# A change to a kernel

A Trainium2 kernel in raw Bass. Each change is traced through the code before it is run; then its result is given, and at the end why.

## The inputs

From the reference program:

~~~python
kernel_name = 'mk_gnn_ffn_d2_gnn_r32_4d0246'
~~~

The reference program's inputs, by name, type and shape:

~~~text
x: float32 [3125, 256]
src: int32 [53125]
dst: int32 [53125]
edge_attr_8: float32 [53125, 8]
edge_weight: float32 [53125]
L0_gnn_W1: float32 [256, 256]
L0_gnn_b1: float32 [256]
L0_gnn_W2: float32 [256, 256]
L0_gnn_b2: float32 [256]
L0_ffn_router_w: float32 [32, 256]
L0_ffn_router_b: float32 [32]
L0_ffn_W1: float32 [32, 256, 64]
L0_ffn_b1: float32 [32, 64]
L0_ffn_W2: float32 [32, 64, 256]
L0_ffn_b2: float32 [32, 256]
L1_gnn_Wq: float32 [256, 256]
L1_gnn_Wk: float32 [256, 256]
L1_gnn_Wv: float32 [256, 256]
L1_gnn_Wo: float32 [256, 256]
L1_ffn_Wg: float32 [8, 256]
L1_ffn_bg: float32 [8]
L1_ffn_W1: float32 [8, 1024, 256]
L1_ffn_b1: float32 [8, 1024]
L1_ffn_W2: float32 [8, 256, 1024]
L1_ffn_b2: float32 [8, 256]
~~~

## The kernel

This version passes the check below. Parts that the changes do not touch are left out, as marked.

~~~python
import concourse.bass as bass
from concourse import mybir
from contextlib import ExitStack, contextmanager
F32 = mybir.dt.float32
I32 = mybir.dt.int32
ALU = mybir.AluOpType
ACT = mybir.ActivationFunctionType
AX = mybir.AxisListType
ds = bass.ds
N, D = 3125, 256
P, NT = 125, 25
KC = D // 128
E = 53125
TE = 128
G = 2
BE = G * TE
NB = 208
ET = NB * G
STEPS = NB + NT - 1
TAB = 240
HALF = TAB // 2
NH, HD = 8, 32
CH = 16
CI = ET // CH
CE = CI * TE
# ... lines 26 to 35 left out
def free(q):
    return q + 1
def done(q, credits=SLOTS):
    return q + 1 + credits
SPENT = []
@contextmanager
def count(nc, name):
    sem = nc.alloc_semaphore(name)
    yield sem
    SPENT.append(sem)
# ... lines 46 to 48 left out
        def _(pool):
            nc.clear_and_free_semaphores(list(SPENT))
# ... lines 51 to 55 left out
def build_network(nc, t, out):
    ctx = ExitStack()
    with ctx:
# ... lines 59 to 62 left out
        s.mean, s.diff, s.m2, s.var, s.std, s.rstd = (
            ctx.enter_context(nc.sbuf_tensor(nm, [P, NT], F32)) for nm in ("mean", "diff", "m2", "var", "std", "rstd"))
# ... lines 65 to 67 left out
        s.col = ctx.enter_context(nc.sbuf_tensor("col", [128, 128], F32))
        s.step_src = ctx.enter_context(nc.sbuf_tensor("step_src", [128, TAB * G], I32))
        s.step_dst = ctx.enter_context(nc.sbuf_tensor("step_dst", [128, TAB * G], F32))
        s.step_srcf = ctx.enter_context(nc.sbuf_tensor("step_srcf", [128, TAB * G], F32))
        s.step_alt = ctx.enter_context(nc.sbuf_tensor("step_alt", [128, TAB * G], F32))
        s.below = ctx.enter_context(nc.sbuf_tensor("below", [128, 128], F32))
        s.zero = ctx.enter_context(nc.sbuf_tensor("zero", [128, SCAT * D // 256], F32))
        s.acc_zeroed = ctx.enter_context(nc.semaphore("acc_zeroed"))
        s.step_w = ctx.enter_context(nc.sbuf_tensor("step_w", [128, TAB * G], F32))
        s.step_node = ctx.enter_context(nc.sbuf_tensor("step_node", [1, TAB], I32))
        s.step_at = ctx.enter_context(nc.sbuf_tensor("step_at", [1, TAB], I32))
# ... lines 79 to 95 left out
        def _(sp):
            x_tiled = t["x"].rearrange("(n p) f -> p n f", p=P)
            for a, b in split_rows():
                sp.dma_start(s.x[a:b, :].rearrange("p (n f) -> p n f", f=D), x_tiled[a:b]).then_inc(s.x_loaded, 16)
            sp.wait_ge(zeros_ok, 1)
            for r in range(ACCS):
                flat = s.acc_dram[r].rearrange("x f -> (x f)").rearrange("(u p y) -> u p y", u=2, p=128)
                for u in range(2):
                    sp.dma_start(flat[u], s.zero[:, :]).then_inc(s.acc_zeroed, 16)
        @block.vector
        def _(dve):
            nc.vector.memset(s.zero[:, :], 0.0).then_inc(zeros_ok, 1)
        @block.gpsimd
        def _(pool):
            pool.memset(s.ident[:, :], 0.0).then_inc(zeroed, 1)
            pool.memset(s.ones[:, :], 1.0).then_inc(made, 1)
            pool.iota(s.col[:, :], [[1, 128]], base=0, channel_multiplier=0,
                      allow_small_or_imprecise_dtypes=True).then_inc(made, 1)
            pool.wait_ge(zeroed, 1)
            pool.affine_select(out=s.ident[:, :], in_=s.ident[:, :], compare_op=ALU.not_equal, fill=1.0,
                               base=0, pattern=[[-1, 128]], channel_multiplier=1).then_inc(made, 1)
            pool.memset(s.below[:, :], 1.0).then_inc(zeroed, 1)
            pool.wait_ge(zeroed, 2)
            pool.affine_select(out=s.below[:, :], in_=s.below[:, :], compare_op=ALU.is_gt, fill=0.0,
                               base=0, pattern=[[-1, 128]], channel_multiplier=1).then_inc(made, 1)
            pool.wait_ge(made, 4)
def step_table(nc, t, s):
    RB = NB // 2
    with ExitStack() as c:
        sb = lambda name, shape, dt=F32: c.enter_context(nc.sbuf_tensor(name, shape, dt))
        sem = lambda name: c.enter_context(count(nc, name))
# ... lines 127 to 147 left out
        loaded, made, link_s = sem("st_loaded"), sem("st_made"), sem("st_link")
        ends_ok, tr_ok, rows_ok, wide_ok, blk_ok = sem("st_e"), sem("st_t"), sem("st_r"), sem("st_w"), sem("st_b")
        gathered, fields_ok, tabs_tr, tabs_free = sem("st_g"), sem("st_f"), sem("st_tt"), sem("st_tf")
        nodes_tr, done, stored = sem("st_nt"), sem("st_d"), sem("st_so")
        stats_ok, scale_link, var_ok, std_ok, h_ok = (sem("st_" + nm) for nm in ("bn", "sl", "vr", "sd", "h"))
        block = c.enter_context(nc.Block())
        jobs = [(u, g, f) for u in range(2) for g in range(G) for f in range(3)]
        @block.sync
        def _(sp):
            sp.dma_start(dst_rows[:, :, :], t["dst_blocks"].rearrange("(u p) e -> p u e", p=RB)).then_inc(loaded, 16)
            sp.dma_start(blk_at[:, :], t["block_at"]).then_inc(loaded, 16)
            sp.wait_ge(fields_ok, 1)
            sp.dma_start(s.src_dram.rearrange("(u p) e -> p u e", p=HALF), f_src[:, :, :]).then_inc(stored, 16)
            sp.wait_ge(stored, 16)
        @block.gpsimd
        def _(pool):
# ... lines 164 to 172 left out
            for u in range(2):
                for buf, name in ((e_src, "src_blocks"), (e_dst, "dst_blocks"), (e_w, "w_blocks")):
                    pool.indirect_dma_start(buf[:, u, :], None, t[name],
                                            bass.IndirectOffsetOnAxis(blk_i[:, u:u + 1], 0)).then_inc(gathered, 16)
        @block.vector
        def _(dve):
            v = nc.vector
            n_link = [0]
            def link(ins):
                n_link[0] += 1
                ins.then_inc(link_s, 1)
                dve.wait_ge(link_s, n_link[0])
            dve.wait_ge(loaded, 32)
# ... lines 186 to 203 left out
            for u in range(2):
# ... lines 205 to 207 left out
                link(v.scalar_tensor_tensor(out=hit[:, u, 1, :], in0=blk[:, :], scalar=res[:, u, 1:2],
                                            in1=wide[:, 1, :], op0=ALU.is_equal, op1=ALU.mult,
                                            accum_out=res[:, u, 2:3]))
                link(v.scalar_tensor_tensor(out=hit[:, u, 2, :], in0=blk[:, :], scalar=res[:, u, 1:2],
                                            in1=blk_at[:, :], op0=ALU.is_equal, op1=ALU.mult,
                                            accum_out=res[:, u, 3:4]))
# ... lines 214 to 245 left out
            v.tensor_copy(s.step_src[:, :], s.step_srcf[:, :]).then_inc(done, 1)
            v.tensor_scalar(s.step_alt[:, :], s.step_srcf[:, :], -1.0, row_no[:, :], ALU.mult, ALU.add).then_inc(done, 1)
            dve.wait_ge(done, 4)
        @block.scalar
        def _(act):
            row_sqrt(nc, s, act, var_ok, std_ok)
# ... lines 252 to 276 left out
def row_scales(nc, s, dve, link_s, var_ok, std_ok):
    v = nc.vector
    n_link = [0]
    def link(ins):
        n_link[0] += 1
        ins.then_inc(link_s, 1)
        dve.wait_ge(link_s, n_link[0])
    st = s.stats[:, :].rearrange("p (n k) -> p k n", k=6)
    v.tensor_tensor(s.mean[:, :], st[:, 1, :], st[:, 4, :], ALU.add)
    v.tensor_tensor(s.diff[:, :], st[:, 1, :], st[:, 4, :], ALU.subtract)
    link(v.tensor_tensor(s.m2[:, :], st[:, 2, :], st[:, 5, :], ALU.add))
    v.tensor_scalar_mul(s.mean[:, :], s.mean[:, :], 0.5)
    link(v.tensor_tensor(s.diff[:, :], s.diff[:, :], s.diff[:, :], ALU.mult))
    link(v.tensor_scalar(s.diff[:, :], s.diff[:, :], 0.25, EPS, ALU.mult, ALU.add))
    v.scalar_tensor_tensor(out=s.var[:, :], in0=s.m2[:, :], scalar=1.0 / D, in1=s.diff[:, :],
                           op0=ALU.mult, op1=ALU.add).then_inc(var_ok, 1)
    dve.wait_ge(std_ok, 1)
    link(v.reciprocal(s.rstd[:, :], s.std[:, :]))
def row_sqrt(nc, s, act, var_ok, std_ok):
    act.wait_ge(var_ok, 1)
    nc.scalar.activation(s.std[:, :], s.var[:, :], ACT.Sqrt).then_inc(std_ok, 1)
def normalized(nc, s, out, n):
    return nc.vector.tensor_scalar(out, s.x[:, ds(n * D, D)], s.mean[:, ds(n, 1)], s.rstd[:, ds(n, 1)],
                                   ALU.subtract, ALU.mult)
def gnn0_scatter(nc, s):
    RING = 8
    BANKS = 4
    LOOPS = STEPS // RING
    HB = RING // 2
    with ExitStack() as c:
        sem = lambda name: c.enter_context(count(nc, "g0_" + name))
        sb = lambda name, shape, dt=F32: c.enter_context(nc.sbuf_tensor("g0_" + name, shape, dt))
# ... lines 309 to 315 stand in the diff
        join = sb("join", [P, SLOTS, BE])
# ... lines 317 to 366 stand in the diff
                                            same[:, k, g, :], start=True, stop=True)
                last.then_inc(joined, 1)
            def spreads(q, k):
                node = pe.value_load(s.step_node[0:1, ds(q, 1)], min_val=0, max_val=NT - 1)
                pe.wait_ge(copied, done(q))
                pe.wait_ge(msg_ok, free(q))
                for g in range(G):
                    last = nc.tensor.matmul(s.bank[2 + k % BANKS][:, g * D:(g + 1) * D],
                                            join[:, k % 2, g * TE:(g + 1) * TE], s.h[:, ds(node * D, D)],
                                            start=True, stop=True)
                last.then_inc(spread, 1)
            pe.sem_inc(joined, RING)
            pe.sem_inc(spread, SLOTS)
            joins(0, 0)
            with pe.Fori(0, LOOPS - 1) as j:
                for k in range(RING):
                    joins(j * RING + k + 1, (k + 1) % RING)
                    spreads(j * RING + k, k)
            for k in range(RING):
                if k < RING - 1:
                    joins(STEPS - RING + k + 1, k + 1)
                spreads(STEPS - RING + k, k)
        @block.scalar
        def _(act):
            def copies(q, k):
                act.wait_ge(joined, done(q, RING))
                act.wait_ge(spread, free(q))
                nc.scalar.copy(join[:, k % 2, :], s.bank[k % 2][0:P, 0:BE]).then_inc(copied, 1)
            def messages(q, k):
                act.wait_ge(spread, done(q))
                act.wait_ge(scattered, free(q))
                nc.scalar.copy(msg[:, k, :, :].rearrange("p g f -> p (g f)"),
                               s.bank[2 + k % BANKS][:, :]).then_inc(msg_ok, 1)
            act.sem_inc(copied, SLOTS)
            act.sem_inc(msg_ok, BANKS)
            copies(0, 0)
            with act.Fori(0, LOOPS - 1) as j:
                for k in range(RING):
                    copies(j * RING + k + 1, (k + 1) % RING)
                    messages(j * RING + k, k)
            for k in range(RING):
                if k < RING - 1:
                    copies(STEPS - RING + k + 1, k + 1)
                messages(STEPS - RING + k, k)
        @block.gpsimd
        def _(pool):
            LAG = ACCS // G
            def scatters(q, k, loop):
                if k >= LAG:
                    pool.wait_ge(landed[k - LAG], (loop + 1) * 16 * G)
                    pool.sem_inc(scattered, 1)
                elif not isinstance(loop, int):
# ... lines 419 to 424 stand in the diff
                    pool.indirect_dma_start(s.acc_dram[r],
                                            bass.IndirectOffsetOnAxis(to[:, k * G + g:k * G + g + 1], 0),
                                            msg[:, k, g, :], None, compute_op=ALU.add).then_inc(landed[k], 16)
            pool.sem_inc(scattered, RING)
            pool.wait_ge(s.acc_zeroed, 2 * ACCS * 16)
            for k in range(RING):
                scatters(k, k, 0)
            with pool.Fori(1, LOOPS) as j:
                for k in range(RING):
                    scatters(j * RING + k, k, j)
            for k in range(RING):
                pool.wait_ge(landed[k], LOOPS * 16 * G)
def gnn0_combine(nc, t, s):
    PAIRS = 4
    BODY = 2 * PAIRS
    with ExitStack() as c:
        sb = lambda name, shape, dt=F32: c.enter_context(nc.sbuf_tensor(name, shape, dt))
        sem = lambda name: c.enter_context(count(nc, name))
# ... lines 443 to 452 left out
        w_ok, mixed, turned, copied, multiplied, scaled, activated, paired, added, stats_ok, b_ok, biased, gate = (
            sem("gc_" + nm) for nm in ("w", "mix", "tr", "cp", "mm", "sc", "act", "pair", "add", "stats", "b", "bias", "gate"))
        block = c.enter_context(nc.Block())
        @block.sync
        def _(sp):
            for i, (wn, bn) in enumerate((("g0_w1", "g0_b1"), ("g0_w2", "g0_b2"))):
                sp.dma_start(w[i][:, :, :], t[wn].rearrange("(k p) f -> p k f", p=128)).then_inc(w_ok, 16)
                sp.dma_start(b[:, i, :], t[bn].to_broadcast([P, D])).then_inc(b_ok, 16)
            def loads(i, k, loop):
                sp.wait_ge(summed, i * 2 + 2)
                for r in range(ACCS):
                    rows = s.acc_dram[r][0:(NT + 1) * P, :].rearrange("(n p) f -> p n f", p=P)
                    for lo, hi in split_rows():
                        sp.dma_start(parts[lo:hi, k, r, :, :], rows[lo:hi, ds(i * 2, 2), :]).then_inc(parts_in[k], 16)
            stages(sp, (NT + 1) // 2, [(0, loads)], PAIRS)
            for k in range(PAIRS):
                sp.wait_ge(parts_in[k], len(range(k, (NT + 1) // 2, PAIRS)) * 2 * ACCS * 16)
        @block.vector
        def _(dve):
# ... lines 472 to 474 left out
            def mixes(q, k, loop):
                if k % 2 == 0:
                    dve.wait_ge(parts_in[k // 2], (loop + 1) * 2 * ACCS * 16)
                v.tensor_reduce(side[:, k % RING, :], parts[:, k // 2, :, k % 2, :].rearrange("p r f -> p f r"), AX.X,
                                ALU.add).then_inc(summed, 1)
                dve.wait_ge(summed, done(q, BODY))
                dve.wait_ge(turned, free(q))
                v.tensor_tensor(mix[:, k % RING, 0, :], s.h[:, ds(q * D, D)], side[:, k % RING, :], ALU.add)
                v.tensor_tensor(mix[:, k % RING, 1, :], s.h[:, ds(q * D, D)], side[:, k % RING, :],
                                ALU.mult).then_inc(mixed, 1)
            def biases(q, k, loop):
                dve.wait_ge(multiplied, done(q, RING))
                dve.wait_ge(added, free(q))
                v.tensor_tensor(flat(emb, k), s.bank[RING + k % RING][0:P, :], b[:, :, :].rearrange("p i f -> p (i f)"),
                                ALU.add).then_inc(biased, 1)
# ... lines 490 to 502 left out
        def _(pool):
            def adds(q, k, loop):
                pool.wait_ge(activated, done(q, RING))
                pool.sem_inc(gate, 1)
                pool.tensor_tensor(emb[:, k, 0, :], emb[:, k, 0, :], emb[:, k, 1, :], ALU.add).then_inc(paired, 1)
                pool.wait_ge(paired, q + 1)
                pool.sem_inc(gate, 1)
                pool.tensor_tensor(s.x[:, ds(q * D, D)], s.x[:, ds(q * D, D)], emb[:, k, 0, :],
                                   ALU.add).then_inc(added, 1)
            pool.sem_inc(added, RING)
            stages(pool, NT, [(0, adds)])
        @block.tensor
        def _(pe):
            def turns(q, k, loop):
                pe.wait_ge(mixed, q + 1)
                pe.wait_ge(copied, free(q))
# ... lines 519 to 522 left out
                last.then_inc(turned, 1)
            def products(q, k, loop):
                pe.wait_ge(copied, done(q, RING))
                pe.wait_ge(biased, free(q))
# ... lines 527 to 532 left out
            pe.sem_inc(turned, RING)
# ... lines 534 to 537 left out
        def _(act):
            def copies(q, k, loop):
                act.wait_ge(turned, done(q, RING))
                act.wait_ge(multiplied, free(q))
                nc.scalar.copy(mix_t[:, k, :, :, :].rearrange("p i c t -> p (i c t)"),
                               s.bank[k][:, 0:2 * KC * P]).then_inc(copied, 1)
            def scales(q, k, loop):
                act.wait_ge(biased, done(q, RING))
                act.wait_ge(activated, q + 1)
                nc.scalar.mul(low[:, k, :, :].rearrange("p i f -> p (i f)"), emb[:, k, :, :].rearrange("p i f -> p (i f)"),
                              0.01).then_inc(scaled, 1)
            act.sem_inc(copied, RING)
            stages(act, NT, [(2, copies), (0, scales)])
class Moe:
    def __init__(self, name, experts, hidden, top, rows, relu_out):
        self.name, self.experts, self.hidden, self.top, self.rows, self.relu_out = name, experts, hidden, top, rows, relu_out
# ... lines 554 to 556 left out
        self.ring = 4 if hidden > 128 else 8
# ... lines 558 to 563 left out
RING = 4
def stages(eng, tiles, parts, ring=RING):
    most = max(lead for lead, _ in parts)
    loops = (tiles - most) // ring
    def at(q, slot, loop):
        for lead, fn in parts:
            item = q + lead
            if not isinstance(q, int) or 0 <= item < tiles:
                k = slot + lead
                fn(item, k % ring, loop + k // ring)
    for q in range(-most, 0):
        for lead, fn in parts:
            if q + lead >= 0:
                fn(q + lead, (q + lead) % ring, (q + lead) // ring)
    with eng.Fori(0, loops) as j:
        for k in range(ring):
            at(j * ring + k, k, j)
    for q in range(loops * ring, tiles):
        at(q, q % ring, q // ring)
def moe(nc, t, s, m, out=None):
    rows = m.tiles * m.rows
    with ExitStack() as c:
        sb = lambda name, shape, dt=F32: c.enter_context(nc.sbuf_tensor(f"{m.name}_{name}", shape, dt))
        m.scores = sb("scores", [P, NT * m.experts])
        m.place = sb("place", [P, m.top, NT], I32)
        m.prob = sb("prob", [P, m.top, NT])
        m.expert = sb("expert", [1, m.tiles], I32)
        m.x_dram = nc.dram_tensor(f"{m.name}_x_dram", (rows, D), F32, kind="Internal").ap()
# ... lines 592 to 598 stand in the diff
    EX = m.experts
    with ExitStack() as c:
        sb = lambda name, shape, dt=F32: c.enter_context(nc.sbuf_tensor(f"{m.name}g_{name}", shape, dt))
        sem = lambda name: c.enter_context(count(nc, f"{m.name}g_{name}"))
        gate = sb("gate", [128, KC, EX])
        bias = sb("bias", [P, EX])
        h_slot = sb("hs", [P, RING, D])
        h_t = sb("hT", [128, RING, KC, 128])
        loaded, zeroed, h_in, h_kept, carry, turned, copied, scored, kept = (
            sem(nm) for nm in ("ld", "z", "h", "hk", "ca", "tr", "cp", "sc", "kp"))
        scale_link, var_ok, std_ok = (sem(nm) for nm in ("sl", "vr", "sd"))
        block = c.enter_context(nc.Block())
        flat = m.x_dram.rearrange("x f -> (x f)")
        piece = s.zero.shape[1]
        whole = m.tiles * m.rows * D // 128
        flat = flat.rearrange("(p y) -> p y", p=128)
        cuts = [(a, min(a + piece, whole)) for a in range(0, whole, piece)]
        @block.sync
        def _(sp):
            sp.dma_start(gate[:, :, :], t[m.name + "_gate"].rearrange("(k p) e -> p k e", p=128)).then_inc(loaded, 16)
            sp.dma_start(bias[:, :], t[m.name + "_gate_b"].to_broadcast([P, EX])).then_inc(loaded, 16)
            for a, b in cuts:
                sp.dma_start(flat[:, a:b], s.zero[:, 0:b - a]).then_inc(zeroed, 16)
            sp.wait_ge(zeroed, 16 * len(cuts))
        @block.tensor
        def _(pe):
            def turns(q, k, loop):
                pe.wait_ge(h_in, done(q, RING))
                pe.wait_ge(copied, free(q))
# ... lines 628 to 630 left out
                last.then_inc(turned, 1)
            def scores(q, k, loop):
                pe.wait_ge(copied, done(q, RING))
                pe.wait_ge(kept, free(q))
# ... lines 635 to 638 left out
            pe.sem_inc(turned, RING)
            pe.sem_inc(scored, RING)
            pe.wait_ge(loaded, 32)
            stages(pe, NT, [(2, turns), (0, scores)])
        @block.vector
        def _(dve):
            def takes(q, k, loop):
                dve.wait_ge(turned, free(q))
                dve.wait_ge(h_kept, free(q))
                normalized(nc, s, h_slot[:, k, :], q).then_inc(h_in, 1)
            def keeps(q, k, loop):
                dve.wait_ge(scored, done(q, RING))
                nc.vector.tensor_tensor(m.scores[:, ds(q * EX, EX)], s.bank[RING + k][0:P, 0:EX], bias[:, :],
                                        ALU.add).then_inc(kept, 1)
# ... lines 653 to 655 left out
            dve.wait_ge(loaded, 32)
# ... lines 657 to 659 left out
        def _(pool):
            def keeps(q, k, loop):
                pool.wait_ge(h_in, done(q, RING))
                pool.sem_inc(carry, 1)
                pool.tensor_copy(s.h[:, ds(q * D, D)], h_slot[:, k, :]).then_inc(h_kept, 1)
            pool.sem_inc(h_kept, RING)
            stages(pool, NT, [(0, keeps)])
            pool.wait_ge(h_kept, done(NT - 1, RING))
        @block.scalar
        def _(act):
            row_sqrt(nc, s, act, var_ok, std_ok)
            act.sem_inc(copied, RING)
            def copies(q, k, loop):
                act.wait_ge(turned, done(q, RING))
                act.wait_ge(scored, free(q))
                nc.scalar.copy(h_t[:, k, :, 0:P], s.bank[k][:, 0:KC * P].rearrange("p (k t) -> p k t", k=KC)
                               ).then_inc(copied, 1)
            stages(act, NT, [(0, copies)])
def choose(nc, s, m):
    EX, W = m.experts, NT * m.experts
    J = (N + m.rows - 1) // m.rows
    with ExitStack() as c:
        sb = lambda name, shape, dt=F32: c.enter_context(nc.sbuf_tensor(f"{m.name}c_{name}", shape, dt))
        sem = lambda name: c.enter_context(count(nc, f"{m.name}c_{name}"))
# ... lines 684 to 686 left out
        which = sb("which", [P, NT])
        cand = sb("cand", [P, W])
        one = sb("one", [P, m.top, W])
        any_ = sb("any", [P, W])
        before = sb("before", [P, P])
# ... lines 692 to 706 left out
        made, link_s, chosen, ranked, gap_ok, exp_ok = (sem(nm) for nm in ("md", "lk", "ch", "rk", "gp", "ex"))
        block = c.enter_context(nc.Block())
# ... lines 709 to 712 left out
        def _(pool):
            pool.iota(ex_no[:, :], [[0, NT], [1, EX]], base=0, channel_multiplier=0,
                      allow_small_or_imprecise_dtypes=True).then_inc(made, 1)
            pool.iota(steps_[:, :], [[m.rows, J]], base=0, channel_multiplier=0,
                      allow_small_or_imprecise_dtypes=True).then_inc(made, 1)
            pool.iota(tile_no[:, :], [[1, m.tiles]], base=0, channel_multiplier=0,
                      allow_small_or_imprecise_dtypes=True).then_inc(made, 1)
            pool.memset(all_[:, :], 1.0).then_inc(made, 1)
            pool.wait_ge(made, 4)
            pool.affine_select(out=before[:, :], in_=all_[:, :], compare_op=ALU.is_gt, fill=0.0,
                               base=0, pattern=[[1, P]], channel_multiplier=-1).then_inc(made, 1)
        @block.vector
        def _(dve):
            v = nc.vector
            n_link = [0]
            def link(ins):
                n_link[0] += 1
                ins.then_inc(link_s, 1)
# ... lines 731 to 763 left out
            for e in range(EX):
                ins = v.tensor_tensor_scan(run[:, e::EX], pos[:, e::EX], totals[:, e::EX], 0.0, ALU.mult, ALU.add)
            link(ins)
            counts = run[:, (NT - 1) * EX:NT * EX]
            link(v.tensor_tensor(over[:, :, :], counts.to_broadcast([P, EX, J]),
                                 steps_[:, :].unsqueeze(1).broadcast_to([P, EX, J]), ALU.is_gt))
            link(v.tensor_reduce(need[:, :], over[:, :, :], AX.X, ALU.add))
            link(v.tensor_tensor_scan(ends[:, :], pos[:, 0:EX], need[:, :], 0.0, ALU.mult, ALU.add))
# ... lines 772 to 774 left out
            link(v.tensor_tensor(pos[:, :], pos[:, :], in_tile[:, :], ALU.add))
            link(v.tensor_tensor(tiles_of(pos[:, :]), tiles_of(pos[:, :]),
                                 base[:, :].unsqueeze(1).broadcast_to([P, NT, EX]), ALU.add))
            for k in range(m.top):
                link(v.tensor_tensor(cand[:, :], pos[:, :], one[:, k, :], ALU.mult))
                link(v.tensor_reduce(place_f[:, k, :], tiles_of(cand[:, :]), AX.X, ALU.add))
            link(v.tensor_copy(m.place[:, :, :], place_f[:, :, :]))
            link(v.tensor_tensor(passed[:, :, :], tile_no[:, :].to_broadcast([1, m.tiles, EX]),
                                 ends[0:1, :].unsqueeze(1).broadcast_to([1, m.tiles, EX]), ALU.is_ge))
            link(v.tensor_reduce(whose[:, :], passed[:, :, :], AX.X, ALU.add))
            link(v.tensor_scalar_min(whose[:, :], whose[:, :], float(EX - 1)))
            link(v.tensor_copy(m.expert[:, :], whose[:, :]))
        @block.scalar
        def _(act):
            if m.top == 2:
                act.wait_ge(gap_ok, 1)
                nc.scalar.activation(gap[:, :], gap[:, :], ACT.Exp).then_inc(exp_ok, 1)
        @block.tensor
        def _(pe):
            pe.wait_ge(chosen, 1)
            for i, (a, b) in enumerate(cuts):
# ... lines 796 to 810 stand in the diff
    HBANKS = 4
    with ExitStack() as c:
        sb = lambda name, shape, dt=F32: c.enter_context(nc.sbuf_tensor(f"{m.name}e_{name}", shape, dt))
        sem = lambda name: c.enter_context(count(nc, f"{m.name}e_{name}"))
        x_in = sb("x", [128, m.ring, SUB, D])
        wts = sb("w", [128, m.ring, m.cols])
        w1 = wts[:, :, 0:KC * m.hidden].rearrange("p s (k h) -> p s k h", k=KC)
        w2 = wts[0:HR, :, m.at_w2:m.at_b1].rearrange("p s (b f) -> p s b f", b=HB)
        b1 = wts[0:HP, :, m.at_b1:m.cols]
        b2 = sb("b2", [128, m.ring, D]) if m.wide else None
        x_t = sb("xT", [128, SLOTS, KC, R])
        hid = sb("hid", [HR, SLOTS, HB, R])
# ... lines 823 to 846 stand in the diff
                pe.wait_ge(loaded[k], (loop + 1) * LOADS)
                pe.wait_ge(copied, free(q))
                for i in range(SUB):
                    for kc in range(KC):
                        last = nc.tensor.transpose(s.bank[k % 2][:, kc * R + i * 128:kc * R + (i + 1) * 128],
                                                   x_in[:, k, i, kc * 128:(kc + 1) * 128], s.ident[:, :])
                last.then_inc(turned, 1)
            def up(q, k, loop):
                pe.wait_ge(copied, done(q))
                for b in range(HB):
                    ps = s.bank[2 + (k * HB + b) % HBANKS][0:HP, 0:R]
                    pe.wait_ge(bent, free(q * HB + b))
                    for kc in range(KC):
                        last = nc.tensor.matmul(ps, w1[:, k, kc, b * HP:(b + 1) * HP], x_t[:, k % 2, kc, :],
                                                start=(kc == 0), stop=(kc == KC - 1))
                    last.then_inc(raised, 1)
            def down(q, k, loop):
                pe.wait_ge(y_ok, free(q) + m.ring - SLOTS)
                for i in range(SUB):
                    ps = s.bank[6 + k % 2][:, i * D:(i + 1) * D]
                    for b in range(HB):
                        if i == 0:
                            pe.wait_ge(bent, done(q * HB + b, HBANKS))
                        last = nc.tensor.matmul(ps, hid[:, k % 2, b, i * 128:(i + 1) * 128], w2[:, k, b, :],
                                                start=(b == 0), stop=(b == HB - 1))
                last.then_inc(lowered, 1)
            pe.sem_inc(turned, SLOTS)
            pe.sem_inc(raised, SLOTS * HB)
            pe.sem_inc(lowered, m.ring)
            if not m.wide:
                pe.wait_ge(ones_ok, 1)
            stages(pe, T, [(2, turns), (1, up), (0, down)], m.ring)
        @block.scalar
        def _(act):
            def bends(q, k, loop):
                act.wait_ge(lowered, free(q) + m.ring - SLOTS)
                for b in range(HB):
                    act.wait_ge(raised, done(q * HB + b, SLOTS * HB))
                    nc.scalar.activation(hid[0:HP, k % 2, b, :], s.bank[2 + (k * HB + b) % HBANKS][0:HP, 0:R], ACT.Relu,
                                         bias=b1[:, k, b:b + 1]).then_inc(bent, 1)
            def stores(q, k, loop):
                act.wait_ge(y_ok, done(q, m.ring))
                act.dma_start(y_tiles[:, ds(q * SUB, SUB), :], y[:, k, :, :]).then_inc(stored[k], 16)
            act.sem_inc(bent, HBANKS)
            stages(act, T, [(1, bends), (0, stores)], m.ring)
            for k in range(m.ring):
                act.wait_ge(stored[k], (T // m.ring + 1) * 16)
        @block.vector
        def _(dve):
            def copies(q, k, loop):
                dve.wait_ge(turned, done(q))
                dve.wait_ge(raised, (q + 1) * HB)
                nc.vector.tensor_copy(x_t[:, k % 2, :, :].rearrange("p k r -> p (k r)"),
                                      s.bank[k % 2][:, 0:KC * R]).then_inc(copied, 1)
            def results(q, k, loop):
                dve.wait_ge(lowered, done(q, m.ring))
                dve.wait_ge(stored[k], (loop + 1) * 16)
                flat, ps = y[:, k, :, :].rearrange("p i f -> p (i f)"), s.bank[6 + k % 2][:, 0:SUB * D]
                if m.relu_out:
                    nc.vector.tensor_scalar_max(flat, ps, 0.0).then_inc(y_ok, 1)
                else:
                    dve.wait_ge(loaded[k], (loop + 1) * LOADS)
                    nc.vector.tensor_tensor(y[:, k, :, :], ps.rearrange("p (i f) -> p i f", i=SUB),
                                            b2[:, k, :].unsqueeze(1).broadcast_to([128, SUB, D]), ALU.add
                                            ).then_inc(y_ok, 1)
            if not m.wide:
                nc.vector.memset(hid[HP:HR, :, :, :], 1.0).then_inc(ones_ok, 1)
            dve.sem_inc(copied, SLOTS)
            dve.sem_inc(y_ok, m.ring)
# ... lines 916 to 918 left out
def gather_back(nc, s, m, out=None):
    RING = 8
    jobs = [(n, k) for n in range(NT) for k in range(m.top)]
    with ExitStack() as c:
        back = c.enter_context(nc.sbuf_tensor(f"{m.name}b_back", [P, RING, D], F32))
# ... lines 924 to 927 left out
        block = c.enter_context(nc.Block())
        @block.gpsimd
        def _(pool):
            for i, (n, k) in enumerate(jobs):
                if i >= RING:
                    pool.wait_ge(added, i - RING + 1)
                pool.indirect_dma_start(back[:, i % RING, :], None, m.y_dram,
                                        bass.IndirectOffsetOnAxis(m.place[:, k, n:n + 1], 0)
                                        ).then_inc(arrived[i % RING], 16)
        @block.vector
        def _(dve):
            for i, (n, k) in enumerate(jobs):
# ... lines 940 to 943 left out
                if m.top == 1:
                    nc.vector.tensor_tensor(x, x, back[:, i % RING, :], ALU.add).then_inc(added, 1)
                else:
                    nc.vector.scalar_tensor_tensor(out=x, in0=back[:, i % RING, :], scalar=m.prob[:, k, n:n + 1],
                                                   in1=x, op0=ALU.mult, op1=ALU.add).then_inc(added, 1)
# ... lines 949 to 955 left out
        if out is not None:
            @block.sync
            def _(sp):
                rows = out.rearrange("(n p) f -> p n f", p=P)
                for n in range(0, NT, GT):
                    sp.wait_ge(added, (n + GT) * m.top)
                    for a, b in split_rows():
                        sp.dma_start(rows[a:b, n:n + GT], s.x[a:b, n * D:(n + GT) * D]
                                     .rearrange("p (n f) -> p n f", f=D)).then_inc(stored, 16)
                sp.wait_ge(stored, NT // GT * 32)
AD = D + NH
def attention(nc, t, s):
    with ExitStack() as c:
        sb = lambda name, shape, dt=F32: c.enter_context(nc.sbuf_tensor("at_" + name, shape, dt))
        s.logits = sb("logits", [128, ET * NH])
        s.acc = sb("acc", [P, NT * AD])
        with nc.sbuf_tensor("at_q", [P, NT * D], F32) as s.q:
# ... lines 973 to 977 left out
def project_qkv(nc, t, s):
    with ExitStack() as c:
        sb = lambda name, shape, dt=F32: c.enter_context(nc.sbuf_tensor("pq_" + name, shape, dt))
        sem = lambda name: c.enter_context(count(nc, "pq_" + name))
# ... lines 982 to 985 left out
        loaded, h_in, turned, copied, made, q_ok, kv_ok = (sem(nm) for nm in ("ld", "h", "tr", "cp", "mm", "q", "kv"))
        scale_link, var_ok, std_ok = (sem(nm) for nm in ("sl", "vr", "sd"))
        stored = [sem(f"st{k}") for k in range(RING)]
        block = c.enter_context(nc.Block())
        @block.tensor
        def _(pe):
            def turns(q, k, loop):
                pe.wait_ge(h_in, done(q, RING))
                pe.wait_ge(copied, free(q) + RING - SLOTS)
# ... lines 995 to 997 left out
                last.then_inc(turned, 1)
            def products(q, k, loop):
                pe.wait_ge(copied, done(q, RING))
                pe.wait_ge(q_ok, free(q))
                pe.wait_ge(kv_ok, free(q))
# ... lines 1003 to 1007 left out
            pe.sem_inc(turned, RING)
            pe.sem_inc(made, RING)
            pe.wait_ge(loaded, 16)
            stages(pe, NT, [(1, turns), (0, products)])
        @block.vector
        def _(dve):
            def takes(q, k, loop):
                dve.wait_ge(turned, free(q))
                normalized(nc, s, h_slot[:, k, :], q).then_inc(h_in, 1)
            def keeps(q, k, loop):
                dve.wait_ge(made, done(q, RING))
                nc.vector.tensor_scalar_mul(s.q[:, ds(q * D, D)], s.bank[2 + k % 2][0:P, 0:D], QSCALE).then_inc(q_ok, 1)
            row_scales(nc, s, dve, scale_link, var_ok, std_ok)
            dve.sem_inc(h_in, RING)
            dve.sem_inc(q_ok, SLOTS)
            stages(dve, NT, [(3, takes), (0, keeps)])
            dve.wait_ge(q_ok, done(NT - 1))
        @block.scalar
        def _(act):
            def copies(q, k, loop):
                act.wait_ge(turned, done(q, RING))
                act.wait_ge(made, free(q))
                nc.scalar.copy(h_t[:, k, :, :].rearrange("p k t -> p (k t)"),
                               s.bank[k % 2][:, 0:KC * P]).then_inc(copied, 1)
# ... lines 1032 to 1042 left out
        def _(sp):
            sp.dma_start(w[:, :, :], t["qkv_w"].rearrange("(k p) f -> p k f", p=128)).then_inc(loaded, 16)
            def stores(q, k, loop):
                sp.wait_ge(kv_ok, done(q))
                for a, b in split_rows():
                    sp.dma_start(s.kv_dram[ds(q * P + a, b - a), :], kv[a:b, k, :]).then_inc(stored[k], 16)
            stages(sp, NT, [(0, stores)])
            for k in range(RING):
                sp.wait_ge(stored[k], (len(range(k, NT, RING)) + 1) * 32)
def edge_logits(nc, t, s):
    RING = 8
    BANKS = 4
    LOOPS = STEPS // RING
    QS = 2
    QUARTERS = RING // QS
    EARLY = 6
    with ExitStack() as c:
        sem = lambda name: c.enter_context(count(nc, "el_" + name))
        sb = lambda name, shape, dt=F32: c.enter_context(nc.sbuf_tensor("el_" + name, shape, dt))
        idx = sb("idx", [128, QUARTERS, QS * G], I32)
        rows = sb("rows", [128, RING, G, 2 * D])
        hot = sb("hot", [128, RING, G, P])
# ... lines 1065 to 1069 left out
        sent = [sem(f"out{k}") for k in range(RING)]
        biased, gate, hot_ok, turned, copied, spread, timed, summed, added = (
            sem(nm) for nm in ("bias", "gate", "hot", "tr", "cp", "sp", "ti", "su", "ad"))
        block = c.enter_context(nc.Block())
# ... lines 1074 to 1098 left out
        def _(pool):
            def gathers(k, loop):
# ... lines 1101 to 1108 left out
                for g in range(G):
                    col = (k % QS) * G + g
# ... lines 1111 to 1148 left out
        def _(dve):
# ... lines 1150 to 1166 left out
            def adds(q, k, loop):
                at = dve.value_load(s.step_at[0:1, ds(q, 1)], min_val=0, max_val=(ET - G) * NH)
# ... lines 1169 to 1179 left out
        def _(sp):
            sp.dma_start(s.logits[:, :], t["edge_bias"]).then_inc(biased, 16)
            sp.sem_inc(added, 1)
            with sp.Fori(0, LOOPS) as j:
                for k in range(RING):
                    sp.wait_ge(landed[k], (j + 1) * 16 * G)
                    sp.dma_start(s.v_dram[ds(j * RING + k, 1), :, :].rearrange("a p f -> p (a f)")
                                 .rearrange("p (g f) -> p g f", g=G), rows[:, k, :, D:2 * D]).then_inc(sent[k], 16)
            for k in range(RING):
                sp.wait_ge(sent[k], LOOPS * 16)
def edge_weights(nc, t, s):
    with ExitStack() as c:
        sem = lambda name: c.enter_context(count(nc, "ew_" + name))
        sb = lambda name, shape, dt=F32: c.enter_context(nc.sbuf_tensor("ew_" + name, shape, dt))
# ... lines 1194 to 1196 left out
        top = sb("top", [128, CE])
# ... lines 1198 to 1204 left out
        loaded, link_s, turned, freed, edge_ok, rows_ok, carry_ok, init_ok, below_ok, exp_ok, back, back_free = (
            sem(nm) for nm in ("ld", "lk", "tr", "fr", "eg", "ro", "ca", "in", "be", "ex", "bk", "bf"))
        block = c.enter_context(nc.Block())
# ... lines 1208 to 1211 left out
        def _(sp):
            sp.dma_start(dst[:, :], t["chunk_dst"]).then_inc(loaded, 16)
# ... lines 1214 to 1240 left out
        def _(dve):
# ... lines 1242 to 1254 left out
            for side in range(2):
# ... lines 1256 to 1266 left out
                for h in range(NH):
                    ins = v.tensor_tensor_scan(seq[:, h, :][:, order], row[:, 1, h, :][:, order],
# ... lines 1269 to 1289 left out
        def _(act):
            for g in range(G):
                nc.scalar.copy(best[:, :].rearrange("p (i g c h) -> p g i c h", g=G, c=CH, h=NH)[:, g],
                               s.logits[:, :].rearrange("p (i c g h) -> p g i c h", g=G, c=CH, h=NH)[:, g]
                               ).then_inc(staged, 1)
            for n, (i, count) in enumerate(turns):
                act.wait_ge(below_ok, n + 1)
                nc.scalar.activation(top[:, i * TE:(i + count) * TE], top[:, i * TE:(i + count) * TE],
                                     ACT.Exp).then_inc(exp_ok, 1)
def weighted_sums(nc, s):
    RING = 8
    LOOPS = STEPS // RING
    with ExitStack() as c:
        sem = lambda name: c.enter_context(count(nc, "ws_" + name))
        sb = lambda name, shape, dt=F32: c.enter_context(nc.sbuf_tensor("ws_" + name, shape, dt))
        vals = sb("vals", [128, RING, G, D])
        hot = sb("hot", [128, RING, G, P])
        wv = sb("wv", [128, RING, G, AD])
        sums = sb("sums", [P, RING, AD])
        loaded = [sem(f"ld{k}") for k in range(RING)]
        zeroed, hot_ok, gate, put, timed, summed, kept, added = (
            sem(nm) for nm in ("z", "hot", "gate", "put", "ti", "su", "kp", "ad"))
        block = c.enter_context(nc.Block())
        @block.sync
        def _(sp):
            with sp.Fori(0, LOOPS) as j:
                for k in range(RING):
                    sp.wait_ge(timed, j * RING + k + 1)
                    sp.dma_start(vals[:, k, :, :].rearrange("p g f -> p (g f)"),
                                 s.v_dram[ds(j * RING + k, 1), :, :].rearrange("a p f -> p (a f)")).then_inc(loaded[k], 16)
        @block.scalar
        def _(act):
            def weights(q, k, loop):
                at = act.value_load(s.step_at[0:1, ds(q, 1)], min_val=0, max_val=(ET - G) * NH)
                act.wait_ge(summed, free(q))
                nc.scalar.copy(wv[:, k, :, D:AD], s.logits[:, ds(at, G * NH)].rearrange("p (g h) -> p g h", g=G)
                               ).then_inc(put, 1)
            def keeps(q, k, loop):
                act.wait_ge(summed, done(q, RING))
                act.wait_ge(added, free(q))
                nc.scalar.copy(sums[:, k, :], s.bank[k][0:P, 0:AD]).then_inc(kept, 1)
            act.sem_inc(kept, RING)
            stages(act, STEPS, [(5, weights), (0, keeps)], ring=RING)
# ... lines 1333 to 1350 left out
        def _(pool):
            def adds(q, k, loop):
                node = pool.value_load(s.step_node[0:1, ds(q, 1)], min_val=0, max_val=NT - 1)
                pool.wait_ge(kept, done(q, RING))
                pool.sem_inc(gate, 1)
                pool.wait_ge(added, q + RING)
                pool.sem_inc(gate, 1)
                here = s.acc[:, ds(node * AD, AD)]
                pool.tensor_tensor(here, here, sums[:, k, :], ALU.add).then_inc(added, 1)
            pool.sem_inc(added, RING)
            pool.wait_ge(zeroed, 1)
            stages(pool, STEPS, [(0, adds)], ring=RING)
            pool.wait_ge(added, STEPS + RING)
# ... lines 1364 to 1377 left out
def project_out(nc, t, s):
    with ExitStack() as c:
        sb = lambda name, shape, dt=F32: c.enter_context(nc.sbuf_tensor("po_" + name, shape, dt))
        sem = lambda name: c.enter_context(count(nc, "po_" + name))
# ... lines 1382 to 1385 left out
        loaded, link_s, scaled, turned, copied, made, added, stats_ok = (
            sem(nm) for nm in ("ld", "lk", "o", "tr", "cp", "mm", "ad", "st"))
        block = c.enter_context(nc.Block())
        @block.sync
        def _(sp):
            sp.dma_start(w[:, :, :], t["o_w"].rearrange("(k p) f -> p k f", p=128)).then_inc(loaded, 16)
# ... lines 1392 to 1437 left out
        def _(act):
            act.sem_inc(copied, RING)
            def copies(q, k, loop):
                act.wait_ge(turned, done(q, RING))
                act.wait_ge(made, free(q))
                nc.scalar.copy(o_t[:, k, :, :].rearrange("p k t -> p (k t)"), s.bank[k][:, 0:KC * P]).then_inc(copied, 1)
            stages(act, NT, [(0, copies)])
def kernel(**inputs):
# ... lines 1446 to 1456 left out
    at = np.array([(d % (CI // G) * CH + d // (CI // G)) * G * NH for d in range(NB)], np.float32)
# ... lines 1458 to 1485 left out
~~~

## The check

Each version is built for the chip and then run in the instruction-level simulator with its race detector on. The run must end, and the outputs must be finite and agree with the reference within bounds. A version can fail by a data race, a semaphore race, a deadlock, NaN or inf, wrong values, a read of memory that it has not written, or a refusal by the build. The simulator fills memory that was never written with NaN and refuses most reads of bytes that still belong to an earlier tile.

## Change 1, to the kernel above

~~~diff
--- before.py
+++ after.py
@@ -309,7 +309,7 @@
         srcs = sb("srcs", [128, 2, HB * BE])
         hot = sb("hot", [128, RING, G, P])
         same = sb("same", [128, RING, G, TE])
-        twin = sb("twin", [128, G, TE])
+        twin = sb("twin", [128, 2, G, TE])
         seen = sb("seen", [128, RING, G])
         shift = sb("shift", [128, RING, G])
         to = sb("to", [128, RING * G], I32)
@@ -317,50 +317,51 @@
         msg = sb("msg", [128, RING, G, D])
         srcs_in = [sem(f"in{b}") for b in range(2)]
         landed = [sem(f"land{k}") for k in range(RING)]
-        built, counted, shifted, joined, copied, spread, msg_ok, scattered, gate = (
+        built, compared, shifted, joined, copied, spread, msg_ok, scattered, gate = (
             sem(nm) for nm in ("built", "cnt", "shf", "join", "cp", "spread", "msg", "scat", "gate"))
         block = c.enter_context(nc.Block())
         @block.sync
         def _(sp):
             with sp.Fori(0, LOOPS) as j:
                 for b in range(2):
-                    sp.wait_ge(built, j * RING + (b + 1) * HB)
+                    sp.wait_ge(compared, j * RING + (b + 1) * HB)
                     rows = s.src_dram.rearrange("(x s) e -> x (s e)", s=HB)[ds(j * 2 + b, 1), :]
                     sp.dma_start(srcs[:, b, :], rows.to_broadcast([128, HB * BE])).then_inc(srcs_in[b], 16)
         @block.vector
         def _(dve):
             v = nc.vector
-            dve.sem_inc(built, RING)
-            with dve.Fori(0, LOOPS) as j:
-                for k in range(RING):
-                    q = j * RING + k
-                    b, at = k // HB, (k % HB) * BE
-                    if k % HB == 0:
-                        dve.wait_ge(srcs_in[b], (j + 1) * 16)
-                    dve.wait_ge(joined, free(q))
-                    for g in range(G):
-                        col = q * G + g
-                        src_row = srcs[:, b, at + g * TE:at + (g + 1) * TE]
-                        v.tensor_scalar(hot[:, k, g, :], s.col[:, 0:P], s.step_dst[:, ds(col, 1)], None, ALU.is_equal)
-                        v.tensor_scalar(same[:, k, g, :], src_row, s.step_srcf[:, ds(col, 1)],
-                                        s.step_w[:, ds(col, 1)], ALU.is_equal, ALU.mult)
-                        ins = v.scalar_tensor_tensor(out=twin[:, g, :], in0=src_row, scalar=s.step_srcf[:, ds(col, 1)],
-                                                     in1=s.below[:, :], op0=ALU.is_equal, op1=ALU.mult,
-                                                     accum_out=seen[:, k, g:g + 1])
-                    ins.then_inc(counted, 1)
-                    dve.wait_ge(counted, q + 1)
-                    v.scalar_tensor_tensor(out=shift[:, k, :], in0=seen[:, k, :], scalar=1.0,
-                                           in1=s.step_alt[:, ds(q * G, G)], op0=ALU.min,
-                                           op1=ALU.mult).then_inc(shifted, 1)
-                    dve.wait_ge(shifted, q + 1)
-                    dve.wait_ge(scattered, free(q))
-                    v.tensor_tensor(to[:, k * G:(k + 1) * G], shift[:, k, :], s.step_srcf[:, ds(q * G, G)],
-                                    ALU.add).then_inc(built, 1)
-            dve.wait_ge(built, done(STEPS - 1, RING))
+            def compares(q, k, loop):
+                if k % HB == 0:
+                    dve.wait_ge(srcs_in[k // HB], (loop + 1) * 16)
+                dve.wait_ge(joined, free(q))
+                v.tensor_tensor(hot[:, k, :, :], s.col[:, 0:P].unsqueeze(1).broadcast_to([128, G, P]),
+                                s.step_dst[:, ds(q * G, G)].to_broadcast([128, G, P]), ALU.is_equal)
+                for g in range(G):
+                    col, at = q * G + g, (k % HB) * BE + g * TE
+                    src_row = srcs[:, k // HB, at:at + TE]
+                    v.tensor_scalar(same[:, k, g, :], src_row, s.step_srcf[:, ds(col, 1)],
+                                    s.step_w[:, ds(col, 1)], ALU.is_equal, ALU.mult)
+                    ins = v.scalar_tensor_tensor(out=twin[:, k % 2, g, :], in0=src_row, scalar=s.step_srcf[:, ds(col, 1)],
+                                                 in1=s.below[:, :], op0=ALU.is_equal, op1=ALU.mult,
+                                                 accum_out=seen[:, k, g:g + 1])
+                ins.then_inc(compared, 1)
+            def shifts(q, k, loop):
+                dve.wait_ge(compared, done(q, RING))
+                v.scalar_tensor_tensor(out=shift[:, k, :], in0=seen[:, k, :], scalar=1.0,
+                                       in1=s.step_alt[:, ds(q * G, G)], op0=ALU.min,
+                                       op1=ALU.mult).then_inc(shifted, 1)
+            def targets(q, k, loop):
+                dve.wait_ge(shifted, q + 1)
+                dve.wait_ge(scattered, free(q))
+                v.tensor_tensor(to[:, k * G:(k + 1) * G], shift[:, k, :], s.step_srcf[:, ds(q * G, G)],
+                                ALU.add).then_inc(built, 1)
+            dve.sem_inc(compared, RING)
+            stages(dve, STEPS, [(2, compares), (1, shifts), (0, targets)], RING)
+            dve.wait_ge(built, STEPS)
         @block.tensor
         def _(pe):
             def joins(q, k):
-                pe.wait_ge(built, done(q, RING))
+                pe.wait_ge(compared, done(q, RING))
                 pe.wait_ge(copied, free(q))
                 for g in range(G):
                     last = nc.tensor.matmul(s.bank[k % 2][0:P, g * TE:(g + 1) * TE], hot[:, k, g, :],
@@ -419,6 +420,8 @@
                     pool.wait_ge(landed[k - LAG + RING], loop * 16 * G)
                     pool.sem_inc(scattered, 1)
                 pool.wait_ge(msg_ok, done(q, BANKS))
+                pool.sem_inc(gate, 1)
+                pool.wait_ge(built, q + 1)
                 pool.sem_inc(gate, 1)
                 for g in range(G):
                     r = (k * G + g) % ACCS
@@ -592,7 +595,6 @@
         m.y_dram = nc.dram_tensor(f"{m.name}_y_dram", (rows, D), F32, kind="Internal").ap()
         gate_scores(nc, t, s, m)
         choose(nc, s, m)
-        sort_rows(nc, s, m)
         expert_tiles(nc, t, s, m)
         gather_back(nc, s, m, out)
 def gate_scores(nc, t, s, m):
@@ -796,15 +798,6 @@
                 nc.tensor.matmul(s.bank[i][0:P, 0:b - a], before[:, :], run[:, a:b], start=True, stop=True)
                 last = nc.tensor.matmul(s.bank[2 + i][0:P, 0:b - a], all_[:, :], run[:, a:b], start=True, stop=True)
             last.then_inc(ranked, 1)
-def sort_rows(nc, s, m):
-    with count(nc, f"{m.name}s_sent") as sent, nc.Block() as block:
-        @block.gpsimd
-        def _(pool):
-            for n in range(NT):
-                for k in range(m.top):
-                    pool.indirect_dma_start(m.x_dram, bass.IndirectOffsetOnAxis(m.place[:, k, n:n + 1], 0),
-                                            s.h[:, n * D:(n + 1) * D], None).then_inc(sent, 16)
-            pool.wait_ge(sent, 16 * NT * m.top)
 def expert_tiles(nc, t, s, m):
     HP, HB, R, SUB, T = m.hp, m.hb, m.rows, m.sub, m.tiles
     HR = HP if m.wide else HP + 1
@@ -823,24 +816,39 @@
         y = sb("y", [128, m.ring, SUB, D])
         loaded = [sem(f"ld{k}") for k in range(m.ring)]
         stored = [sem(f"st{k}") for k in range(m.ring)]
-        turned, copied, raised, bent, lowered, y_ok, ones_ok = (
-            sem(nm) for nm in ("tr", "cp", "up", "relu", "down", "y", "one"))
+        sent, turned, copied, raised, bent, lowered, y_ok, ones_ok = (
+            sem(nm) for nm in ("sent", "tr", "cp", "up", "relu", "down", "y", "one"))
         block = c.enter_context(nc.Block())
         LOADS = (3 if m.wide else 2) * 16
         x_tiles = m.x_dram.rearrange("(x r) f -> r x f", r=128)
         y_tiles = m.y_dram.rearrange("(x r) f -> r x f", r=128)
         @block.sync
         def _(sp):
-            def loads(q, k, loop):
+            def loads(q, k):
                 e = sp.value_load(m.expert[0:1, ds(q, 1)], min_val=0, max_val=m.experts - 1)
                 sp.wait_ge(lowered, free(q))
-                sp.dma_start(x_in[:, k, :, :], x_tiles[:, ds(q * SUB, SUB), :]).then_inc(loaded[k], 16)
                 sp.dma_start(wts[:, k, :], t[m.name + "_w"][ds(e * 128, 128), :]).then_inc(loaded[k], 16)
                 if m.wide:
                     sp.wait_ge(y_ok, free(q))
                     sp.dma_start(b2[:, k, :], t[m.name + "_b2"][ds(e, 1), :].to_broadcast([128, D])
                                  ).then_inc(loaded[k], 16)
-            stages(sp, T, [(0, loads)], m.ring)
+            def row_loads(q, k):
+                sp.dma_start(x_in[:, k, :, :], x_tiles[:, ds(q * SUB, SUB), :]).then_inc(loaded[k], 16)
+            for q in range(m.ring):
+                loads(q, q)
+            sp.wait_ge(sent, 16 * NT * m.top)
+            for q in range(m.ring):
+                row_loads(q, q)
+            with sp.Fori(1, T // m.ring) as j:
+                for k in range(m.ring):
+                    loads(j * m.ring + k, k)
+                    row_loads(j * m.ring + k, k)
+        @block.gpsimd
+        def _(pool):
+            for n in range(NT):
+                for k in range(m.top):
+                    pool.indirect_dma_start(m.x_dram, bass.IndirectOffsetOnAxis(m.place[:, k, n:n + 1], 0),
+                                            s.h[:, n * D:(n + 1) * D], None).then_inc(sent, 16)
         @block.tensor
         def _(pe):
             def turns(q, k, loop):
~~~

### Trace

**Step 1. The hunks.**
- `twin` grows from `[128, G, TE]` to `[128, 2, G, TE]`, which adds 1 KiB per partition.
- Semaphore `counted` becomes `compared` (same name string `cnt`).
- The sync loop waits on `compared` instead of `built`.
- The vector loop becomes `compares` (lead 2), `shifts` (lead 1) and `targets` (lead 0) through `stages`; `compared` is preset by 8 and `built` has no preset.
- `hot` is written by one broadcast `tensor_tensor`.
- `joins` waits on `compared`.
- `scatters` adds a `gate` increment and a wait on `built`.
- `sort_rows` goes away; its scatters move into `expert_tiles`, with semaphore `sent`.
- The sync loads there split into `loads` and `row_loads`, with a hand-written loop.

**Step 2. Loop counts in the scatter.** `STEPS` = 208 + 25 - 1 = 232, `RING` = 8, `LOOPS` = 29. `stages` has `most` = 2 and `loops` = 230 // 8 = 28. The prologue runs compares(0), compares(1), shifts(0). Trip j=0, k=0 runs compares(2), shifts(1), targets(0). At j=27, k=7, q=223 gives compares(225), slot 1, loop 28. The tail runs q = 224..231; compares(232) and compares(233) are dropped, as is shifts(232). Each function covers 0..231 once.

**Step 3. `srcs`.** Does the load overwrite a row still being compared? Sync waits for `j*8 + (b+1)*4`. After compares(q), `compared` is 8 + q + 1. For j=1, b=0 the wait is 12, so q=3 is complete, the last reader of half 0. For j=28, b=1 it is 232, so q=223 is complete, the last reader of half 1 in loop 27. In the other direction, compares(224) has k=0 and loop 28 and waits for 29*16 on `srcs_in[0]`; compares(8), reached at k=6 of trip 0, gets loop 0 + 8//8 = 1 and waits 32. Both match the DMA count.

**Step 4. `hot` and `same`.** compares(q) waits `joined >= q+1`; with the preset of 8, that is joins(q-8) complete. joins(q) waits `compared >= q+9`, which is compares(q) complete. The increment sits on the last of the five vector instructions. The Trainium skill's page on TensorE calls the vector queue strict FIFO, so the earlier four have their place before it. The slots close in both directions.

**Step 5. `twin`.** compares(q+2) overwrites the half of compares(q). In the preceding trip shifts(q) waited `compared >= q+9`. Thus compares(q) had completed; two halves are exactly enough.

**Step 6. `seen`, `shift`.** The same-engine read after write needs a semaphore, by the vector page's warning about DRAIN. shifts(q) waits for compares(q), including its accumulator outputs, and targets(q) waits `shifted >= q+1`, with no preset on `shifted`. Can shifts(q+8) overwrite `shift[k]` before targets(q) has read it? shifts(q+8) waits for compares(q+8), issued six trips after targets(q) on the same FIFO engine, so the read is past. For `seen`, targets(q) has waited for shifts(q) long before compares(q+8).

**Step 7. `to`.** It was formerly ordered before the scatter through `built` and `joins`; that path is gone. The new `pool.wait_ge(built, q + 1)` replaces it: targets(q) makes `built` = q+1. At q=0 the wait is 1, at q=231 it is 232. Reuse: targets(q) waits `scattered >= q+1`, and with the preset of 8 that means the landing of scatter q-8, as before. The two pool waits have `sem_inc(gate, 1)` between and after, and nothing waits on `gate`. The final `dve.wait_ge(built, STEPS)` is 232, equal to the increments.

**Step 8. Is there a cycle?** targets(q) needs scatters through q-8 landed, reported when the pool enters scatters(q-8+LAG). For that the pool finishes issuing scatters(q-9+LAG), which needs messages and `built` up to that index. The value of `ACCS` is left out, but any LAG up to 8 asks at most for index q-1. compares has already run to q+2, so joins up to q+1 can go, and spreads(q-1) needs only joins(q) issued before it. compares(q+2) needs joins(q-6). No loop closes.

**Step 9. The broadcast operand.** `s.col[:, 0:P].unsqueeze(1).broadcast_to([128, G, P])` is `[128, 2, 125]`. `s.step_dst[:, ds(q*G, G)].to_broadcast([128, G, P])` turns `[128, 2]` into the same shape, in the way that `counts.to_broadcast([P, EX, J])` does. `hot[:, k, :, :]` is `[128, 2, 125]`. All are fp32 in SBUF from partition 0, so no different quadrants meet. The values equal the former per-g comparison.

**Step 10. Moved scatters.** Who orders the writes of `x_dram` before its reads? The pool issues 25*top scatters, each adding 16 to `sent`. Sync waits `16 * NT * m.top`, the full total, before the first row load; a full total cannot be met early. Zeroing ended in `gate_scores` with its own wait in an earlier block; `s.h` and `m.place` were also complete in earlier blocks and are only read here. The removed `pool.wait_ge(sent, ...)` has its equal on sync, so the block cannot end with scatters open.

**Step 11. Loads per slot.** `loaded[k]` receives the weight (and `b2` if wide) plus the row load: 32 or 48, equal to `LOADS`. PE and vector wait only for the full multiple, so the changed order cannot satisfy them half-way. For q >= ring, `loads(q)` waits `lowered >= q+1`, which is down(q-ring), before `row_loads(q)` overwrites `x_in[k]`; turns(q-ring) is earlier on PE. For q < ring the preset `pe.sem_inc(lowered, m.ring)` opens the weights. PE, waiting on `loaded`, feeds nothing that the pool needs, so the wait on `sent` makes no cycle.

**Step 12. The dropped tail.** `stages` also ran tiles `loops*ring .. T-1`; `Fori(1, T // m.ring)` does not. If T is no multiple of the ring, PE would wait for ever on the last tiles. The line that sets `m.tiles` is left out. The printed `act.wait_ge(stored[k], (T // m.ring + 1) * 16)` asks one value for every k, preset included: it covers all stores only if each slot gets exactly T // ring of them. With a remainder, the last stores would be unordered with `gather_back`'s reads in the checked kernel. So T is a multiple, and 4 or 8 static plus the loop cover it.

**Step 13. Weighing.** No fault was found. The riskiest new access is the pool's read of `to`, closed by `pool.wait_ge(built, q + 1)`; the next is the row load from `x_dram`, closed by the full-count wait on `sent`. What remains is the unseen tile count. The forecast is that the version passes.

Verdict before the run: it passes the check (chance of passing: 87 in 100).

### Result

The version passed the check.

## Why change 1 passed

A near version failed with a data race:

~~~text
RaceCondition: Single-core race (core 0)
WRITE(g0_twin) without proper synchronization with prior op WRITE(g0_twin) which is DVE instruction #116, but this WRITE is only synchronized with DVE instructions through #113.
[cut]
~~~

From that version to this one:

~~~diff
--- before.py
+++ after.py
@@ -310,5 +310,5 @@
         hot = sb("hot", [128, RING, G, P])
         same = sb("same", [128, RING, G, TE])
-        twin = sb("twin", [128, G, TE])
+        twin = sb("twin", [128, 2, G, TE])
         seen = sb("seen", [128, RING, G])
         shift = sb("shift", [128, RING, G])
@@ -342,5 +342,5 @@
                     v.tensor_scalar(same[:, k, g, :], src_row, s.step_srcf[:, ds(col, 1)],
                                     s.step_w[:, ds(col, 1)], ALU.is_equal, ALU.mult)
-                    ins = v.scalar_tensor_tensor(out=twin[:, g, :], in0=src_row, scalar=s.step_srcf[:, ds(col, 1)],
+                    ins = v.scalar_tensor_tensor(out=twin[:, k % 2, g, :], in0=src_row, scalar=s.step_srcf[:, ds(col, 1)],
                                                  in1=s.below[:, :], op0=ALU.is_equal, op1=ALU.mult,
                                                  accum_out=seen[:, k, g:g + 1])
~~~

The place most easily broken is the vector scratch `twin`. `compares` now runs two steps ahead of `targets`, and the only vector wait on `compared` is in `shifts`. In a trip the order is compares(q+2), shifts(q+1), targets(q). When compares(q+2) is issued, the latest such wait is that of shifts(q), `dve.wait_ge(compared, done(q, RING))`, or q+9: compares(q) has completed and compares(q+1) may not have. With `twin[:, k % 2, g, :]`, compares(q+2) reuses only the half of compares(q), and compares(q+1) has the other.

The near version kept one `twin` pair for all steps. The message reports a write of `g0_twin` against the earlier write, DVE #116, with synchronization only through #113. The likely pair is compares(1) against compares(0) in the prologue, where no wait on `compared` stands between them; the message does not name the steps. The pre-change loop was protected by `dve.wait_ge(counted, q + 1)` before each next step.

The rule comes from the message: on the vector engine, program order alone does not order two writes. The vector page warns of unsynchronized same-engine read-after-write, not of this pair. The other new order, the pool's read of `to`, is held by `pool.wait_ge(built, q + 1)`.

On a chip. No chip run of this version is shown, and a pass in the simulator leaves that open.

The trace in hindsight. The forecast was right. Step 5 decided it: shifts(q) waits for q+9 on `compared`, so two halves of `twin` are exactly enough for a lead of two; step 13 nevertheless ranked `to` and the row load as riskiest. Step 12 rested on left-out lines: `m.tiles` is not printed, and divisibility by the ring was inferred from `(T // m.ring + 1) * 16`. The passing run settles that doubt, since dropped tiles would have left the tensor engine waiting on `loaded[k]`. Step 8 left `ACCS` unseen and argued for every LAG up to 8; the run ended without deadlock.

To carry over. When a vector loop is software-pipelined, count for each scratch buffer how many later steps are issued before a wait covers its last write or read, even if the buffer is only a discarded output, and give it one slot more than that count: here, for `twin`, which nothing reads, one later step, compares(q+1), is issued before shifts(q) waits, so two slots.
